# A change to a kernel

A Trainium2 kernel in Tile. Each change is traced through the code before it is run; then its result is given, and at the end why.

## The inputs

From the reference program:

~~~python
kernel_name = 'mk_seq_postln_d2_jaxref_r8_99f123'
~~~

The reference program's inputs, by name, type and shape:

~~~text
L0_attn_x: float32 [8, 256, 128]
L0_attn_W_dkv: float32 [128, 32]
L0_attn_W_uk: float32 [32, 512]
L0_attn_W_uv: float32 [32, 512]
L0_attn_W_dq: float32 [128, 64]
L0_attn_W_uq: float32 [64, 512]
L0_attn_W_qr: float32 [64, 256]
L0_attn_W_kr: float32 [128, 32]
L0_attn_W_out: float32 [512, 128]
L0_attn_idx_wq: float32 [128, 256]
L0_attn_idx_wk: float32 [128, 64]
L0_attn_idx_w: float32 [4]
L0_attn_raw_delta: float32 [16]
L0_ffn_Wr: float32 [128, 8]
L0_ffn_br: float32 [8]
L0_ffn_W1: float32 [8, 128, 512]
L0_ffn_W2: float32 [8, 512, 128]
L1_attn_A: float32 [128, 16, 16]
L1_attn_Bp: float32 [128, 16]
L1_attn_Cp: float32 [128, 16]
L1_attn_Dp: float32 [128]
L1_attn_Wg: float32 [128, 128]
L1_attn_bg: float32 [128]
L1_attn_gamma: float32 [128]
L1_attn_beta: float32 [128]
L1_ffn_enc_W: float32 [128, 256]
L1_ffn_enc_b: float32 [256]
L1_ffn_s2c_W: float32 [256, 64]
L1_ffn_s2c_b: float32 [64]
L1_ffn_rW1: float32 [64, 64]
L1_ffn_rb1: float32 [64]
L1_ffn_rW2: float32 [64, 8]
L1_ffn_rb2: float32 [8]
L1_ffn_We1: float32 [8, 64, 128]
L1_ffn_be1: float32 [8, 128]
L1_ffn_We2: float32 [8, 128, 64]
L1_ffn_be2: float32 [8, 64]
L1_ffn_c2s_W: float32 [64, 256]
L1_ffn_c2s_b: float32 [256]
L1_ffn_dec_W: float32 [256, 128]
L1_ffn_dec_b: float32 [128]
L1_ffn_ln_g: float32 [128]
L1_ffn_ln_b: float32 [128]
~~~

## The kernel

This version passes the check below. Parts that the changes do not touch are left out, as marked.

~~~python
import math
from contextlib import ExitStack
from itertools import chain
import numpy as np
import concourse.bass as bass
import concourse.tile as tile
from concourse import mybir
from concourse._compat import with_exitstack
F32 = mybir.dt.float32
U32 = mybir.dt.uint32
I32 = mybir.dt.int32
U8 = mybir.dt.uint8
AF = mybir.ActivationFunctionType
ALU = mybir.AluOpType
AX = mybir.AxisListType
PSUM = bass.MemoryType.PSUM
DRAM = bass.MemoryType.DRAM
P = 128
B, L, D = 8, 256, 128
NT = B * L // P
CKV, CQ, NH, DH, DR = 32, 64, 8, 64, 32
HALF = DR // 2
NIH = 4
KTS, LW = 96, 64
KPAST = KTS - LW
TB0 = 32
WIN = LW + TB0
KEYS = WIN + KPAST
NWIN = (L - LW) // TB0
NEG = -1.0e30
GONE = -3.0e38
UNSEEN = -2.0e38
E0, FFN0 = 8, 512
NS = 16
H1, M1, E1 = 256, 64, 8
HE1 = H1 // 2
EPS = 1e-5
SCALE = (DH + DR) ** -0.5
TB1 = 64
NK = L // TB1
NIOTA = 24
LN_EXP = "natural_log_exp_and_others"
GELU = "gelu_and_others"
SIGMOID = "sigmoid_and_others"
GROUPS = ((0, 6), (6, 2))
KW = TB1 - 1 + L
DCH = 4
SOON = 48
UNITS = 3
HALVES = ((0, 0), (0, 1), (1, 0), (2, 0), (1, 1), (2, 1))
HK = 8 * KPAST
def shape_constants():
    ident = np.eye(P, dtype=np.float32)
    rev = np.ascontiguousarray(ident[::-1])
    def no(ok, out=NEG):
        return np.where(ok, 0.0, out).astype(np.float32)
# ... lines 57 to 65 left out
    first = np.tile(np.arange(8, 0, -1, dtype=np.float32), (P, 1))
    count = np.tile(np.arange(NIOTA, dtype=np.float32), (P, 1))
# ... lines 68 to 79 left out
    before = np.triu(np.ones((P, P), np.float32), 1)
    return {"c_eye": np.concatenate([ident, rev, before, np.ones((P, P), np.float32), *own_rows], 1).astype(np.float32), "c_masks": masks, "c_angles": angles, "c_angles_g": angles_g}
@with_exitstack
def tile_two_layers(ctx: ExitStack, tc: tile.TileContext, a: dict, out: bass.AP):
    nc = tc.nc
    const = ctx.enter_context(tc.tile_pool(name="const", bufs=1))
    big = ctx.enter_context(tc.tile_pool(name="big", bufs=1))
    dram = ctx.enter_context(tc.tile_pool(name="dram", bufs=1, space=DRAM))
    banks = ctx.enter_context(ExitStack())
    psum = banks.enter_context(tc.tile_pool(name="psum", bufs=2, space=PSUM))
    def ps(tag, name):
        return psum.tile([P, 512], F32, tag=tag, name=name, bufs={"e": 1, "x": 3}.get(tag))
    def cload(name, shape, src, eng=None, slow=False, pool=const):
        t = pool.tile(shape, F32, tag=name, name=name)
        if slow:
            with nc.allow_non_contiguous_dma(reason="small parameter"):
                (eng or nc.sync).dma_start(out=t, in_=src)
        else:
            (eng or nc.sync).dma_start(out=t, in_=src)
        return t
    def row(name, src, n, pool=const):
        return cload(name, [1, n], src.rearrange("(o n) -> o n", o=1), pool=pool)
    def column(name, src, n, pool=const):
        return cload(name, [n, 1], src.rearrange("(n o) -> n o", o=1), slow=True, pool=pool)
    def spread(name, src, n, pool=const):
        return cload(name, [P, n], src.partition_broadcast(P), pool=pool)
    lw = ctx.enter_context(tc.tile_pool(name="lw", bufs=1))
    work = ctx.enter_context(tc.tile_pool(name="work", bufs=2))
    during = ctx.enter_context(ExitStack())
    att = during.enter_context(tc.tile_pool(name="att", bufs=2))
    asking = ctx.enter_context(ExitStack())
    ask = asking.enter_context(tc.tile_pool(name="ask", bufs=2))
    prepared = ctx.enter_context(ExitStack())
    prep = prepared.enter_context(tc.tile_pool(name="prep", bufs=1, side="right"))
# ... lines 114 to 118 left out
    dl = prep.tile([P, HALF + 1], F32, name="dl")
# ... lines 120 to 126 left out
    x = big.tile([P, NT, D], F32, name="x")
    nc.sync.dma_start(out=x[:, 0:2, :], in_=x_src[:, 0:2, :])
    eye = const.tile([P, 4 * P], F32, name="eye")
    ident, rev, before, every = (eye[:, u * P : (u + 1) * P] for u in range(4))
    eyes = att.tile([P, 4, P], F32, name="eyes", bufs=1)
# ... lines 132 to 135 left out
    masks = const.tile([P, edges[5]], F32, name="masks")
    m_ia, m_ib, first8, count, own = (masks[:, u:v] for u, v in zip(edges[:5], edges[1:6]))
    allowed = [att.tile([P, 8 * KEYS], F32, name=f"allowed{f}", bufs=1) for f in range(2)]
    nc.sync.dma_start(out=masks, in_=a["c_masks"][:, : edges[5]])
    ang = prep.tile([P, 2, 4, HALF], F32, name="ang")
# ... lines 141 to 143 left out
    wki = const.tile([P, 2 * DH], F32, name="wki")
    nc.scalar.dma_start(out=wki[:, 0:DH], in_=a["L0_attn_idx_wk"])
    nc.scalar.dma_start(out=wki[:, DH : 2 * DH], in_=a["L0_attn_idx_wk"])
    wkv = const.tile([P, 64], F32, name="wkv")
    nc.scalar.dma_start(out=wkv[:, 0:32], in_=a["L0_attn_W_kr"])
    nc.scalar.dma_start(out=wkv[:, 32:64], in_=a["L0_attn_W_dkv"])
    wuq = prep.tile([CQ, NH * DH], F32, name="wuq")
    nc.scalar.dma_start(out=wuq, in_=a["L0_attn_W_uq"])
    wuk = prep.tile([CKV, NH * DH], F32, name="wuk")
    nc.scalar.dma_start(out=wuk, in_=a["L0_attn_W_uk"])
    wdq = cload("wdq", [P, CQ], a["L0_attn_W_dq"])
    wq_all = const.tile([CQ, 512], F32, name="wq_all")
    nc.sync.dma_start(out=wq_all[:, 0:256], in_=a["L0_attn_W_qr"])
    ag = prep.tile([P, UNITS, 2, 2, HK], F32, name="ag")
# ... lines 158 to 165 left out
    eps = const.tile([P, 1], F32, name="eps")
    nc.vector.memset(eps, EPS)
    ones = const.tile([1, P], F32, name="ones")
    nc.vector.memset(ones, 1.0)
    minus_half = const.tile([P, NT], F32, name="minus_half")
    nc.vector.memset(minus_half, -0.5)
    zero = const.tile([P, D], F32, name="zero")
    nc.vector.memset(zero, 0.0)
    half_pi = prep.tile([P, 1], F32, name="half_pi")
    nc.vector.memset(half_pi, math.pi / 2)
    xgr = big.tile([P, TB1, NK, B], F32, name="xgr")
    tables = [dram.tile([L, CKV], F32, tag=f"table{b}", name=f"table{b}") for b in range(B)]
    lists = [dram.tile([192, KPAST], U8, tag=f"list{b}", name=f"list{b}") for b in range(B)]
    kpad = dram.tile([D, KW], F32, tag="kpad", name="kpad")
    onehot = const.tile([P, NT, E0], F32, name="onehot")
    best_prob = const.tile([P, NT], F32, name="best_prob")
    place = const.tile([P, NT], F32, name="place")
    places = const.tile([P, NT], U32, name="places")
    sorted_in = [dram.tile([(2 * n * E0 + E0 - 1) * P, D], F32, tag=f"in{b}", name=f"sorted_in{b}") for b, n in GROUPS]
    sorted_out = [dram.tile([(2 * n + E0 - 1) * P, D], F32, tag=f"out{b}", name=f"sorted_out{b}") for b, n in GROUPS]
    bases = []
    for k, (_, nb) in enumerate(GROUPS):
        bases.append(const.tile([P, E0], F32, name=f"base{k}"))
    qbds = [att.tile([P, 2, 4, NH, TB0], F32, tag=f"qbd{f}", name=f"qbd{f}", bufs=1) for f in range(2)]
    qws = [att.tile([2 * DR, 4, NH, TB0], F32, tag=f"qw{f}", name=f"qw{f}", bufs=1) for f in range(2)]
# ... lines 191 to 194 left out
    sg = prep.tile([P, HALF + 1], F32, name="sg")
    nc.vector.reciprocal(sg, dl)
    sh, ch, sd, cd = (prep.tile([P, HALF + 1], F32, name=name) for name in ("sh", "ch", "sd", "cd"))
# ... lines 198 to 200 left out
    cs = const.tile([P, 4, 4, HALF], F32, name="cs")
    cg = ask.tile([P, UNITS, 2, 2, HK], F32, name="cg", bufs=1)
    wql = wq_all[:, 256:512].rearrange("p (q r c) -> p q r c", q=NH // 2, r=2)
    wuvo = const.tile([P, 2, D], F32, name="wuvo")
    wgT = const.tile([P, D], F32, name="wgT")
    wr = lw.tile([P, E0], F32, name="wr")
    br = lw.tile([P, E0], F32, name="br")
    bg = lw.tile([P, D], F32, name="bg")
    def heads_on_partitions(w, n, name):
        t = prep.tile([P, NH // 2, n], F32, name=name)
        pt = ps("x", name + "_ps")
        for q in range(NH // 2):
            nc.tensor.transpose(pt[:, q * n : (q + 1) * n], w[:, q * P : (q + 1) * P], ident[:n, :n])
        yield
        nc.vector.tensor_copy(t.rearrange("p q n -> p (q n)"), pt[:, : NH // 2 * n])
        return t
    angled, clear = set(), set()
    def angles_of_gathered(u):
        cdp, sdp = cd[:, HALF:], sd[:, HALF:]
        for v in range(2):
            tg = prep.tile([P, 2, HK], F32, tag="tg", name=f"tg{u}_{v}", bufs=2)
            nc.vector.tensor_scalar_mul(tg, ag[:, u, :, 1 - v, :], sdp)
            nc.vector.scalar_tensor_tensor(
                cg[:, u, :, v, :], ag[:, u, :, v, :], cdp, tg, ALU.mult, ALU.add if v else ALU.subtract
            )
            yield
        angled.add(u)
    def preparation():
# ... lines 229 to 231 left out
        u1, u2, v1, v2 = (prep.tile([P, 4, HALF], F32, name=name) for name in ("u1", "u2", "v1", "v2"))
# ... lines 233 to 255 left out
    def further_preparation():
        nc.sync.dma_start(out=eye[:, P : 4 * P], in_=a["c_eye"][:, P : 4 * P])
        wuv = prep.tile([CKV, NH * DH], F32, name="wuv")
        nc.sync.dma_start(out=wuv, in_=a["L0_attn_W_uv"])
        wout = prep.tile([P, NH // 2, D], F32, name="wout")
        nc.sync.dma_start(out=wout, in_=a["L0_attn_W_out"].rearrange("(q p) e -> p q e", p=P))
        nc.sync.dma_start(out=x[:, 4:NT, :], in_=x_src[:, 4:NT, :])
        wg = prep.tile([P, D], F32, name="wg")
# ... lines 264 to 289 left out
        for k, (_, nb) in enumerate(GROUPS):
# ... lines 291 to 293 left out
    def cleared():
        for k, t in enumerate(sorted_in):
            n = t.shape[0] // P
            tv = t.rearrange("(p n) d -> p n d", p=P)
            for n0 in range(0, n, 4):
                m = min(4, n - n0)
                nc.sync.dma_start(out=tv[:, n0 : n0 + m, :], in_=zero.unsqueeze(1).to_broadcast([P, m, D]))
                yield
            clear.add(k)
    def transposed(src, name):
        n = src.shape[1]
        pt = ps("t", name + "_ps")
        for f in range(n):
            nc.tensor.transpose(pt[:, f * P : (f + 1) * P], src[:, f, :], ident)
        t = work.tile([P, 4 * P] if n > 2 else [P, 2 * P], F32, tag=f"xT{n}", name=name, bufs=4)
        nc.scalar.copy(t[:, : n * P], pt[:, : n * P])
        return t
    def transposed_steps(src, name, tag="x", copy=None):
        n = src.shape[1]
        pt = ps(tag, name + "_ps")
        for f in range(n):
            nc.tensor.transpose(pt[:, f * P : (f + 1) * P], src[:, f, :], ident)
        yield
        t = work.tile([P, 2 * P], F32, tag=f"xT{n}", name=name, bufs=4)
        (copy or nc.scalar.copy)(t[:, : n * P], pt[:, : n * P])
        yield
        return t
    def finish(steps):
        for _ in steps:
            pass
    def moments(src, n, tag):
        st = work.tile([P, n, 6], F32, tag=tag + "_st", name=tag + "_st")
        mv = work.tile([P, n, 2], F32, tag=tag + "_mv", name=tag + "_mv")
        for f in range(n):
            nc.vector.bn_stats(st[:, f, :], src[:, f, :])
        for f in range(n):
            nc.vector.bn_aggr(mv[:, f, :], st[:, f, :])
        return mv
    def normalised(dst, src, n, tag, on_pool=False):
        mv = moments(src, n, tag)
        rs = work.tile([P, n], F32, tag=tag + "_rs", name=tag + "_rs")
        if on_pool:
            ve = work.tile([P, n], F32, tag=tag + "_ve", name=tag + "_ve")
            nc.vector.tensor_scalar_add(ve, mv[:, :, 1], EPS)
            nc.gpsimd.tensor_tensor(rs, ve, minus_half[:, :n], ALU.pow)
        else:
            nc.scalar.activation(rs, mv[:, :, 1], AF.Ln, bias=eps)
            nc.scalar.activation(rs, rs, AF.Exp, scale=-0.5)
        for f in range(n):
            nc.vector.tensor_scalar(dst[:, f, :], src[:, f, :], mv[:, f, 0:1], rs[:, f : f + 1], ALU.subtract, ALU.mult)
    def normalised_steps(dst, src, n, tag):
        mv = moments(src, n, tag)
        yield
        rs = work.tile([P, n], F32, tag=tag + "_rs", name=tag + "_rs")
        nc.scalar.activation(rs, mv[:, :, 1], AF.Ln, bias=eps)
        nc.scalar.activation(rs, rs, AF.Exp, scale=-0.5)
        yield
        for f in range(n):
            nc.vector.tensor_scalar(dst[:, f, :], src[:, f, :], mv[:, f, 0:1], rs[:, f : f + 1], ALU.subtract, ALU.mult)
        yield
    def rotated(dst, src, tmp, table, n):
        nc.vector.tensor_mul(tmp[..., 0:HALF], src[..., HALF:DR], table[2])
        nc.vector.tensor_mul(tmp[..., HALF:DR], src[..., 0:HALF], table[3])
        yield
        nc.vector.tensor_mul(dst, src, table[0])
        yield
        nc.vector.tensor_add(dst, dst, tmp)
    def angle_table(at, shape):
        n = len(at)
        whole = cs[:, at[0] : at[0] + n].rearrange("p v u i -> p v (u i)")
        def over(t):
            return t.unsqueeze(2).to_broadcast(shape + [t.shape[-1]])
        return {
            0: over(whole[:, :, 0:DR]),
            2: over(whole[:, :, DR : DR + HALF]),
            3: over(whole[:, :, DR + HALF : 2 * DR]),
        }
    def picked(b, st):
        xb = x[:, 2 * b : 2 * b + 2, :]
# ... lines 373 to 382 left out
        qiT = ask.tile([P, 2, L], F32, tag="qiT", name=f"qiT_{b}", bufs=1)
        nc.scalar.copy(qiT.rearrange("p c t -> p (c t)"), pq)
        kiT = ask.tile([P, L], F32, tag="kiT", name=f"kiT_{b}", bufs=1)
        nc.scalar.copy(kiT, pk[:, :L])
        tab = att.tile([P, 2, 4, DR], F32, tag="tab", name=f"tab_{b}", bufs=3)
# ... lines 388 to 390 left out
        ak = ask.tile([P, 2, DR], F32, tag="ak", name=f"ak_{b}")
# ... lines 392 to 402 left out
        win = att.tile([WIN, NWIN, CKV], F32, tag="win", name=f"win_{b}", bufs=3)
# ... lines 404 to 406 left out
        def best(t0, n, m, f):
# ... lines 408 to 417 left out
            sc = ask.tile([P, 2, 2, 192], F32, tag="isc", name=f"isc_{b}_{t0}", bufs=1)
# ... lines 419 to 423 left out
            cur = ask.tile([P, 192], F32, tag="cur0", name=f"cur_{b}_{t0}")
# ... lines 425 to 430 left out
            top = ask.tile([P, KPAST], F32, tag="top", name=f"top_{b}_{t0}")
            idx = ask.tile([P, KPAST], U32, tag="idx", name=f"idx_{b}_{t0}")
            for r in range(KPAST // 8):
# ... lines 434 to 436 left out
                if r + 1 < KPAST // 8:
                    nxt = ask.tile([P, 192], F32, tag=f"cur{(r + 1) % 2}", name=f"cur_{b}_{t0}_{r}")
# ... lines 439 to 441 left out
            idxs = ask.tile([P, KPAST], U8, tag="idxs", name=f"idxs_{b}_{t0}")
# ... lines 443 to 446 left out
            for u in range((t0 - 64) // 64, (t0 - 64 + n) // 64):
                m = KTS if u == 0 else P
                ib = ask.tile([P, 16, 4 * KPAST], U8, tag=f"idxb{u}", name=f"idxb_{b}_{u}", bufs=1)
# ... lines 450 to 460 left out
    def gathered(b, st, halves):
        tab = st["tab"]
        def chosen(u, h):
            hot = []
            for k in range(2 if u == 2 else 1):
                m = (KTS if u == 0 else P, 64)[k]
                t = ask.tile([P, 2, 4, 4 * KPAST], F32, tag="hot", name=f"hot_{b}_{u}_{h}_{k}", bufs=3)
# ... lines 468 to 475 left out
        def rows_of(pt, c, hot):
            for k, m, t in hot:
                for i in range(4):
                    nc.tensor.matmul(
                        pt[DR * i : DR * (i + 1), :], tab[:m, k, c, :], t[:m, :, i, :],
                        start=k == 0, stop=k == len(hot) - 1,
                    )
        def turned(u, h, pm):
            t1 = ask.tile([P, 2, HK], F32, tag="gtmp", name=f"gtmp_{b}_{u}_{h}")
            nc.vector.tensor_mul(t1.rearrange("p v k -> p (v k)"), pm, cg[:, u, h].rearrange("p v k -> p (v k)"))
            return t1
        def complete(u, h, t1, pl):
            kg = att.tile([P, 2, 8, KPAST], F32, tag="kg", name=f"kg_{b}_{u}_{h}", bufs=7)
            kgf = kg.rearrange("p k q r -> p k (q r)")
            rows = att.tile([P, 8, CKV], F32, tag="rows", name=f"rows_{b}_{u}_{h}", bufs=7)
            nc.scalar.copy(kgf[:, 1], pl[:, :HK])
            nc.vector.transpose(out=rows.rearrange("p q c -> p (q c)"), in_=pl[:, :HK])
            nc.gpsimd.tensor_tensor(kgf[:, 0], t1[:, 0], t1[:, 1], ALU.add)
            gathers.append((st, u, h))
            st["kg", u, h] = kg, rows
# ... lines 496 to 517 left out
    def asked(b, st):
        xT, tab = st["xT"], st["tab"]
        tmk = ask.tile([P, 2, 1, DR], F32, tag="tmk", name=f"tmk_{b}")
# ... lines 521 to 524 left out
        cqT = ask.tile([CQ, 2, 4, TB0], F32, tag="cqT", name=f"cqT_{b}", bufs=1)
        nc.vector.tensor_copy(cqT, pc[:CQ, :L].rearrange("p (f q a) -> p f a q", f=2, a=4))
        yield
        kst = att.tile([2 * DR, L], F32, tag="kst", name=f"kst_{b}")
# ... lines 529 to 536 left out
        qd = att.tile([P, 2, 2, NH, TB0], F32, tag="qd", name=f"qd_{b}", bufs=1)
        ab = ask.tile([P, 2, NH, DR], F32, tag="rtmp", name=f"ab_{b}", bufs=1)
        mu = ask.tile([P, 2, NH, DR], F32, tag="mu", name=f"mu_{b}", bufs=1)
# ... lines 540 to 554 left out
        tmp = ask.tile([P, 2, NH, DR], F32, tag="rtmp", name=f"rtmp_{b}", bufs=1)
        qr = ask.tile([P, 2, NH, DR], F32, tag="qr", name=f"qr_{b}", bufs=1)
# ... lines 557 to 564 left out
    def as_weights(st, f):
        for i in range(4):
            rows = slice(TB0 * i, TB0 * (i + 1))
            nc.sync.dma_start(out=qbds[f][rows, :, i], in_=st["qd"][rows, f])
            for k in range(2):
                nc.sync.dma_start(out=qws[f][DR * k : DR * (k + 1), i], in_=st["qd"][rows, f, k])
    def placed(st, f):
        for i in range(4):
            copy = nc.scalar.copy if i < 2 else nc.vector.tensor_copy
            rows = slice(TB0 * i, TB0 * (i + 1))
            for k in range(2):
                copy(qws[f][DR * k : DR * (k + 1), i], st["qd"][rows, f, k])
            copy(qbds[f][rows, :, i], st["qd"][rows, f])
    class Group:
        def __init__(self, b, f, g, st):
            self.b, self.f, self.g, self.st = b, f, g, st
            self.name = f"{b}_{f}_{g}"
            self.fours = [self.four(j) for j in range(4)]
        def four(self, j):
            f, g, st = self.f, self.g, self.st
            kg, rows = st["kg", j // 2 + 1 if f else 0, g // 4]
            i = 4 * (j % 2) + g % 4
            return max(0, 4 * f + j - 2), kg[:, :, i, :], rows[:, i, :]
        def scores(self):
            f, g, st = self.f, self.g, self.st
            s = ps("s", f"s_{self.name}")
            for j, (w, _, _) in enumerate(self.fours):
                nc.tensor.matmul(
# ... lines 593 to 603 left out
            self.sm = att.tile([P, KEYS], F32, tag="sm", name=f"sm_{self.name}")
            self.stat = att.tile([P, 4], F32, tag="stat", name=f"stat_{self.name}", bufs=4)
# ... lines 606 to 609 left out
        def exponentials(self):
            nc.scalar.activation(
                self.sm, self.sm, AF.Exp, bias=self.stat[:, 0:1], scale=-1.0, accum_out=self.stat[:, 1:2]
            )
        def weights(self):
            nc.vector.reciprocal(self.stat[:, 2:3], self.stat[:, 1:2])
            self.en = att.tile([P, KEYS], F32, tag="en", name=f"en_{self.name}", bufs=3)
            nc.scalar.activation(self.en, self.sm, AF.Copy, scale=self.stat[:, 2:3])
        def turned(self):
            pe = ps("e", f"pe_{self.name}")
            for k in range(2):
                for i in range(4):
                    rows = slice(TB0 * i, TB0 * (i + 1))
                    nc.tensor.matmul(
                        pe[rows, k * P : (k + 1) * P], self.en[:, WIN:KEYS] if k else self.en[:, rows],
                        own_rows[i] if k else ident, start=True, stop=True,
                    )
            self.eT = att.tile([P, 2, P], F32, tag="eT", name=f"eT_{self.name}", bufs=3)
            nc.scalar.copy(self.eT.rearrange("p k t -> p (k t)"), pe[:, 0 : 2 * P])
        def latents(self):
            g, st = self.g, self.st
            if g == 0:
                st["po"] = ps("o", f"pav_{self.name}")
            for k in range(2):
                for j, (w, _, rows) in enumerate(self.fours):
                    js = slice(TB0 * j, TB0 * (j + 1))
                    nc.tensor.matmul(
                        st["po"][js, TB0 * g : TB0 * (g + 1)], rows if k else st["win"][:, w, :], self.eT[: P if k else WIN, k, js],
                        start=k == 0, stop=k == 1,
                    )
            if g % 4 == 3:
                for u in (1, 2) if self.f else (0,):
                    st["done", u, g // 4] = True
    def projected(b, f, st):
        if f == 0:
            st["x1p"] = work.tile([P, 2, D], F32, tag="x1p", name=f"x1p_{b}")
        x1p, po = st["x1p"], st["po"]
        olt = work.tile([P, NH, CKV], F32, tag="olt", name=f"olt_{b}_{f}")
        nc.vector.transpose(out=olt, in_=po[:, : TB0 * 8].rearrange("p (t h) -> p h t", h=NH))
        yield
        yield
        pt = ps("x", f"polT_{b}_{f}")
        for k in range(2):
            nc.tensor.transpose(pt[:, k * P : (k + 1) * P], olt[:, 4 * k : 4 * (k + 1), :].rearrange("p h c -> p (h c)"), ident)
        yield
        olT = work.tile([P, 2, P], F32, tag="olT", name=f"olT_{b}_{f}")
        nc.scalar.copy(olT.rearrange("p k t -> p (k t)"), pt[:, : 2 * P])
        yield
        yield
        pp = ps("o", f"pproj_{b}_{f}")
        for k in range(2):
            nc.tensor.matmul(pp[:, :D], olT[:, k, :], wuvo[:, k, :], start=k == 0, stop=k == 1)
        yield
        nc.vector.tensor_add(x1p[:, f, :], pp[:, :D], x[:, 2 * b + f, :])
        if f:
            yield
            yield from normalised_steps(x[:, 2 * b : 2 * b + 2, :], x1p, 2, "ln1")
            st["normed"] = True
            yield from routed0(b)
    def first_best(dst, val, n, top, tag):
        nc.vector.tensor_reduce(top, val, AX.X, ALU.max)
        nc.vector.tensor_tensor(dst, val, top.unsqueeze(2).to_broadcast([P, n, 8]), ALU.is_equal)
        nc.vector.tensor_mul(dst, dst, first8.unsqueeze(1).to_broadcast([P, n, 8]))
        lead = work.tile([P, n], F32, tag=tag + "_lead", name=tag + "_lead")
        nc.vector.tensor_reduce(lead, dst, AX.X, ALU.max)
        nc.vector.tensor_tensor(dst, dst, lead.unsqueeze(2).to_broadcast([P, n, 8]), ALU.is_equal)
    def routed0(b):
        k = next(k for k, (b0, nb) in enumerate(GROUPS) if b0 <= b < b0 + nb)
        ts = slice(2 * b, 2 * b + 2)
        x1T = yield from transposed_steps(x[:, ts, :], f"x1T_{b}")
        pr = ps("x", f"prt_{b}")
        for f in range(2):
            fs = slice(f * E0, (f + 1) * E0)
            nc.tensor.matmul(pr[:, fs], x1T[:, f * P : (f + 1) * P], wr, start=True, stop=True)
        yield
        rt = work.tile([P, 2, E0], F32, tag="rt", name=f"rt_{b}")
# ... lines 686 to 692 left out
        route = work.tile([P, 2, E0], F32, tag="route", name=f"route_{b}")
# ... lines 694 to 698 left out
        ohf = oh.rearrange("p t e -> p (t e)")
        pc = ps("x", f"pcount_{b}")
        nc.tensor.matmul(pc[:, : 2 * E0], before, ohf, start=True, stop=True)
        nc.tensor.matmul(pc[:, 2 * E0 : 4 * E0], every, ohf, start=True, stop=True)
        yield
        rank, cnt = (pc[:, u * 2 * E0 : (u + 1) * 2 * E0].rearrange("p (t e) -> p t e", e=E0) for u in range(2))
        base, at = bases[k], work.tile([P, 2, E0], F32, tag="mat", name=f"mat_{b}")
# ... lines 706 to 711 left out
        nc.vector.tensor_copy(places[:, ts], place[:, ts])
        while k not in clear:
            yield
        for f in range(2):
# ... lines 716 to 719 left out
            )
        state[b]["placed"] = True
        yield
    def listed(k, t0, nt, ns):
        used = work.tile([P, E0], F32, tag="mused", name=f"mused_{k}", bufs=1)
        ends = work.tile([P, E0], F32, tag="mends", name=f"mends_{k}", bufs=1)
        rows = work.tile([P, NIOTA], F32, tag="mrows", name=f"mrows_{k}", bufs=1)
        more = work.tile([P, E0, nt], F32, tag=f"mmore{k}", name=f"mmore_{k}", bufs=1)
        own = work.tile([P, E0], F32, tag="mown", name=f"mown_{k}", bufs=1)
# ... lines 729 to 741 left out
        past = work.tile([P, ns, E0], F32, tag=f"mpast{k}", name=f"mpast_{k}", bufs=1)
        whose = work.tile([P, ns, 2], F32, tag=f"mwhose{k}", name=f"mwhose_{k}", bufs=1)
# ... lines 744 to 755 left out
        expert = work.tile([P, ns, 2], I32, tag=f"mexpert{k}", name=f"mexpert_{k}", bufs=1)
        nc.vector.tensor_copy(expert, whose)
        yield
        less = work.tile([P, E0], F32, tag="mless", name=f"mless_{k}", bufs=1)
# ... lines 760 to 762 left out
        at = work.tile([P, nt, E0], F32, tag=f"mless{k}", name=f"mlesst_{k}", bufs=1)
        nc.vector.tensor_mul(at, onehot[:, t0 : t0 + nt, :], less.unsqueeze(1).to_broadcast([P, nt, E0]))
        short = work.tile([P, nt], F32, tag=f"mshort{k}", name=f"mshort_{k}", bufs=1)
        nc.vector.tensor_reduce(short, at, AX.X, ALU.add)
        nc.vector.scalar_tensor_tensor(short, short, float(P), place[:, t0 : t0 + nt], ALU.mult, ALU.add)
        shorti = work.tile([P, nt], U32, tag=f"mshorti{k}", name=f"mshorti_{k}", bufs=1)
# ... lines 769 to 772 left out
    def experts(k):
        b0, nb = GROUPS[k]
        t0, nt = 2 * b0, 2 * nb
        ns = nt + E0 - 1
        while not ex:
            yield
        expert, short = yield from listed(k, t0, nt, ns)
        alone = k == len(GROUPS) - 1
        xss = {}
        def number(i, u, most):
            return nc.values_load(
                expert[0:1, i, u : u + 1], engines=(engines.SP,), min_val=0, max_val=most,
                skip_runtime_bounds_check_because="counts of comparisons and sums of them, bounded by the shapes",
            )
        def rows(i):
            for v in range(i, min(i + 2, ns)):
                r = number(v, 1, sorted_in[k].shape[0] - P)
                xss[v] = ex[0].tile([P, D], F32, tag="mxs", name=f"mxs_{k}_{v}", bufs=6)
                nc.sync.dma_start(out=xss[v], in_=sorted_in[k][bass.ds(r, P), :])
        def loaded(i):
            e = number(i, 0, E0 - 1)
            w1 = ex[0].tile([P, FFN0], F32, tag="w1", name=f"w1_{k}_{i}", bufs=4)
            nc.sync.dma_start(out=w1, in_=a["L0_ffn_W1"][bass.ds(e, 1)].rearrange("e p f -> p (e f)"))
            w2 = ex[0].tile([P, FFN0 // P, D], F32, tag="w2", name=f"w2_{k}_{i}", bufs=4)
            nc.sync.dma_start(out=w2, in_=a["L0_ffn_W2"][bass.ds(e, 1)].rearrange("e (c p) d -> p (e c) d", p=P))
            return i, w1, w2
        def on_features(i, now):
            pt = ps("e" if alone else "x", f"pmxT_{k}_{i}")
            for u, (i_, _, _) in enumerate(now):
                nc.tensor.transpose(pt[:, u * P : (u + 1) * P], xss.pop(i_), ident)
            yield
            xsT = ex[0].tile([P, 2 * P], F32, tag="mxsT", name=f"mxsT_{k}_{i}", bufs=2)
            nc.vector.tensor_copy(xsT[:, : len(now) * P], pt[:, : len(now) * P])
            return xsT
        def stored(i, n, py):
            ys = ex[0].tile([P, 2, D], F32, tag="mys", name=f"mys_{k}_{i}")
            nc.vector.tensor_copy(ys[:, :n].rearrange("p u d -> p (u d)"), py[:, : n * D])
            nc.sync.dma_start(
                out=sorted_out[k][i * P : (i + n) * P, :].rearrange("(u p) d -> p u d", p=P), in_=ys[:, :n]
            )
        def two(i):
            return [loaded(v) for v in range(i, min(i + 2, ns))]
        if not alone:
            rows(0)
        now = two(0)
        if alone:
            rows(0)
        rows(2)
        if alone:
            state[B - 1]["listed"] = True
        for _ in range(3):
            yield
        xsT = yield from on_features(0, now)
        yield
        def hidden(i, now, xsT):
            ph = [ps("x", f"ph_{k}_{i}_{u}") for u in range(len(now))]
            for u, (_, w1, _) in enumerate(now):
                for c in range(FFN0 // P):
                    cs_ = slice(c * P, (c + 1) * P)
                    nc.tensor.matmul(ph[u][:, cs_], w1[:, cs_], xsT[:, u * P : (u + 1) * P], start=True, stop=True)
            return ph
        def gelus(i, ph):
            hT = [ex[0].tile([P, FFN0 // P, P], F32, tag="hT", name=f"hT_{k}_{i}_{u}", bufs=4) for u in range(len(ph))]
            for u, p in enumerate(ph):
                nc.scalar.activation(hT[u].rearrange("p c t -> p (c t)"), p, AF.Gelu)
            if not alone:
                nc.scalar.preload_act_table_set(LN_EXP)
            return hT
        def summed(i, now, hT):
            py = ps("o" if alone else "x", f"py_{k}_{i}")
            for u, (_, _, w2) in enumerate(now):
                for c in range(FFN0 // P):
                    nc.tensor.matmul(
                        py[:, u * D : (u + 1) * D], hT[u][:, c, :], w2[:, c, :], start=c == 0, stop=c == FFN0 // P - 1
                    )
            return i, len(now), py
        last = before_ = None
        for i in range(0, ns, 2):
            ph = hidden(i, now, xsT)
            if last:
                stored(*last)
                last = None
            if not alone:
                ahead = two(i + 2)
                rows(i + 4)
                yield
                hT = gelus(i, ph)
                if ahead:
                    xsT = yield from on_features(i + 2, ahead)
                else:
                    yield
                last = summed(i, now, hT)
                yield
            else:
                if before_:
                    last = summed(*before_)
                ahead = two(i + 2)
                rows(i + 4)
                if len(ahead) < 2:
                    state[B - 1]["loaded"] = True
                before_ = i, now, gelus(i, ph)
                if ahead:
                    xsT = yield from on_features(i + 2, ahead)
                yield
            now = ahead
        if alone:
            stored(*last)
            last = summed(*before_)
# ... lines 881 to 883 left out
        if alone:
            state[B - 1]["ended"] = True
        for b in range(b0, b0 + nb):
            back = returned(b, k, short[:, 2 * (b - b0) : 2 * (b - b0) + 2])
            if alone:
                next(back)
                sides.append((back, 1))
            else:
                if b - b0 < 3:
                    next(back)
                waiting.append((back, 1))
    waiting = []
    def returned(b, k, row):
        back = work.tile([P, 2, D], F32, tag="mback", name=f"mback_{b}", bufs=3)
        for f in range(2):
            nc.gpsimd.indirect_dma_start(
                out=back[:, f, :], out_offset=None, in_=sorted_out[k][:],
                in_offset=bass.IndirectOffsetOnAxis(ap=row[:, f : f + 1], axis=0),
            )
        yield
        yield
        acc = work.tile([P, 2, D], F32, tag="acc", name=f"acc_{b}")
        for f in range(2):
            t = 2 * b + f
            nc.vector.scalar_tensor_tensor(
                acc[:, f, :], back[:, f, :], best_prob[:, t : t + 1], x[:, t, :], ALU.mult, ALU.add
            )
        mv = moments(acc, 2, "ln2")
        rs = work.tile([P, 2], F32, tag="ln2_rs", name=f"ln2_rs_{b}")
        nc.vector.tensor_scalar_add(rs, mv[:, :, 1], EPS)
        yield
        nc.gpsimd.tensor_tensor(rs, rs, minus_half[:, :2], ALU.pow)
        yield
        for f in range(2):
            nc.vector.tensor_scalar(
                x[:, 2 * b + f, :], acc[:, f, :], mv[:, f, 0:1], rs[:, f : f + 1], ALU.subtract, ALU.mult
            )
        yield
        yield from gated(b)
    def gated(b):
        xb = x[:, 2 * b : 2 * b + 2, :]
        x2T = yield from transposed_steps(xb, f"x2T_{b}", tag=tags["gate"])
        pg = ps(tags["gate"], f"pg_{b}")
        for f in range(2):
            fs = slice(f * D, (f + 1) * D)
            nc.tensor.matmul(pg[:, fs], x2T[:, f * P : (f + 1) * P], wgT, start=True, stop=True)
        yield
        gt = work.tile([P, 2, D], F32, tag="gt", name=f"gt_{b}")
        gtf = gt.rearrange("p f d -> p (f d)")
        nc.vector.tensor_tensor(
            gt, pg[:, : 2 * D].rearrange("p (f d) -> p f d", d=D), bg.unsqueeze(1).to_broadcast([P, 2, D]), ALU.add
        )
        nc.scalar.activation(gtf, gtf, AF.Tanh, scale=0.5)
        yield
        sg = work.tile([P, 2, D], F32, tag="sgt", name=f"sgt_{b}")
        nc.vector.scalar_tensor_tensor(sg, gt, 1.0, xb, ALU.add, ALU.mult)
        yield
        pv = ps(tags["gate"], f"pv_{b}")
        for k in range(NK // 2):
            for r in range(2):
                rows = slice(TB1 * r, TB1 * (r + 1))
                nc.tensor.matmul(
                    pv[rows, 2 * TB1 * k : 2 * TB1 * (k + 1)], rev[:, P - TB1 * (k + 1) : P - TB1 * k], sg[:, :, rows],
                    start=True, stop=True,
                )
        yield
        nc.scalar.activation(
            xgr[:, :, :, b].rearrange("p d (f k) -> p k f d", f=2),
            pv[:, : NK * TB1].rearrange("p (k f d) -> p k f d", f=2, d=TB1), AF.Copy, scale=0.5,
        )
    def response():
        with tc.tile_pool(name="resp", bufs=1, side="right") as rp:
            nn = NS * NS
            amat = rp.tile([P, NS, NS], F32, name="amat")
            nc.sync.dma_start(out=amat, in_=a["L1_attn_A"])
            w = rp.tile([P, NS, NS], F32, name="wresp")
            nc.sync.dma_start(out=w[:, 0, :], in_=a["L1_attn_Bp"])
            u = rp.tile([P, NS, NS], F32, name="uresp")
            nc.sync.dma_start(out=u[:, 0, :], in_=a["L1_attn_Cp"])
            dp = rp.tile([P, 1], F32, name="dp")
            with nc.allow_non_contiguous_dma(reason="small parameter"):
                nc.sync.dma_start(out=dp, in_=a["L1_attn_Dp"].rearrange("(d o) -> d o", o=1))
            kt = rp.tile([P, KW], F32, name="kt")
            nc.vector.memset(kt, 0.0)
            def times(dst, x, y, n):
                last = None
                for n0 in range(0, n, 4):
                    rows = slice(n0, min(n0 + 4, n))
                    k = rows.stop - n0
                    t = rp.tile([P, 4, NS, NS], F32, tag="tmp", name="tmp", bufs=2)
# ... lines 974 to 985 left out
            while n < NS:
                yield from times(w[:, n : 2 * n, :], w[:, 0:n, :], power, n)
                sq = rp.tile([P, NS, NS], F32, tag=f"pow{n}", name=f"pow{n}")
                yield from times(sq, power, power, NS)
                power, n = sq, 2 * n
            for i in range(NS - 1):
                t = rp.tile([P, NS, NS], F32, tag="tmu", name="tmu")
# ... lines 993 to 995 left out
                nc.vector.tensor_reduce(u[:, i + 1, :], t, AX.X, ALU.add)
            yield from times(kt[:, TB1 - 1 : KW].rearrange("p (s t) -> p s t", t=NS), u, w.rearrange("p t n -> p n t"), NS)
            nc.vector.tensor_scalar(kt[:, TB1 - 1 : TB1], kt[:, TB1 - 1 : TB1], dp, 1.0, ALU.add, ALU.add)
            nc.sync.dma_start(out=kpad, in_=kt)
        ex.append(ctx.enter_context(tc.tile_pool(name="ex", bufs=2, side="right")))
    def toeplitz(first, t, end):
        kb = kpad[:]
        for d0 in range(first, end, DCH):
            for r in range(2):
                nc.sync.dma_start(
                    out=t[TB1 * r : TB1 * (r + 1), d0 - first : d0 - first + DCH, :],
                    in_=bass.AP(
                        tensor=kb.tensor, offset=kb.offset + (TB1 * r + d0) * KW, ap=[[1, TB1], [KW, DCH], [1, L]]
                    ),
                )
            yield
    toep = []
    soon = ctx.enter_context(ExitStack())
    def toeplitz_soon():
        asking.close()
        first = soon.enter_context(tc.tile_pool(name="soon", bufs=1, side="right"))
        toep.append((0, first.tile([P, SOON, L], F32, name="toep0")))
        sides.append((chain(range(8), toeplitz(*toep[0], SOON)), 1))
    state = [{} for _ in range(B)]
    groups = [(b, f, g) for b in range(B) for f in range(2) for g in range(8)]
    sides, ticks, tags = [], [0], {"gate": "x"}
    def tick():
        ticks[0] += 1
        for side in list(sides):
            if ticks[0] % side[1] == 0 and next(side[0], sides) is sides:
                sides.remove(side)
    def beginning(steps, every_=1):
        sides.append((steps, every_))
        yield
    def unready(b, f, g):
        st = state[b]
        return "kst" not in st or any(("kg", u, g // 4) not in st for u in ((1, 2) if f else (0,)))
    sides.append((picked(0, state[0]), 1))
    for _ in range(3):
        tick()
    sides.append((chain(preparation(), asked(0, state[0])), 1))
    while unready(0, 0, 0):
        tick()
    sides.append((chain(further_preparation(), beginning(response(), 1)), 1))
    late = [None, None, None]
    for n in range(len(groups) + 3):
        now = None
        if n < len(groups):
            b, f, g = groups[n]
            for k in range(1, B):
                if n == max(0, 16 * k - 22):
                    sides.append((picked(k, state[k]), 1))
            if (f, g) == (0, 5) and b + 1 < B:
                sides.append((asked(b + 1, state[b + 1]), 1))
            if (f, g) == (0, 1):
                as_weights(state[b], 1)
            while unready(b, f, g):
                tick()
            if b == B - 1 and not toep and not unready(b, 1, 7) and not unready(b, 1, 0):
                toeplitz_soon()
            now = Group(b, f, g, state[b])
            now.scores()
        third, second, _ = late
        if second:
            second.turned()
        if third:
            third.latents()
            if third.g == 7:
                then = [experts(k) for k, (b0, nb) in enumerate(GROUPS) if (b0 + nb - 1, 1) == (third.b, third.f)]
                ending = chain(projected(third.b, third.f, state[third.b]), *then)
                if n < len(groups) + 2:
                    sides.append((ending, 1))
        if now:
            now.exponentials()
# ... lines 1070 to 1075 left out
    tw = ctx.enter_context(tc.tile_pool(name="tw", bufs=1))
    conv = ctx.enter_context(ExitStack())
    cp = conv.enter_context(tc.tile_pool(name="conv", bufs=1, side="right"))
    toep.append((SOON, cp.tile([P, TB1 - SOON, L], F32, name="toep1")))
    finish(toeplitz(*toep[1], TB1))
    gamma, beta, lng, lnb = (tw.tile([P, D], F32, name=name) for name in ("gamma", "beta", "lng", "lnb"))
    encw = tw.tile([P, H1], F32, name="encw")
    encb, c2sb = (tw.tile([P, 2], F32, name=name) for name in ("encb", "c2sb"))
    s2cw = tw.tile([P, 2, 2, M1], F32, name="s2cw")
    s2cb = tw.tile([P, 1], F32, name="s2cb")
    we1 = tw.tile([P, E1 // 2, HE1], F32, name="we1")
    c2sw = tw.tile([P, H1], F32, name="c2sw")
    rw1 = tw.tile([P, 64], F32, name="rw1")
    rb1 = tw.tile([P, 1], F32, name="rb1")
    rw2 = tw.tile([P, E1], F32, name="rw2")
    rb2 = tw.tile([P, E1], F32, name="rb2")
    be1 = tw.tile([HE1, E1], F32, name="be1")
    we2 = tw.tile([HE1, E1, M1], F32, name="we2")
    be2 = tw.tile([E1, M1], F32, name="be2")
    decw = tw.tile([P, 2, D], F32, name="decw")
    decb = tw.tile([P, D], F32, name="decb")
# ... lines 1097 to 1123 left out
    for _ in range(5):
        next(loads)
    tags["gate"] = "s"
    def step(most):
        for steps in [ending] + [side[0] for side in sides[:most]]:
            if next(steps, sides) is sides:
                sides[:] = [side for side in sides if side[0] is not steps]
    while "placed" not in state[B - 1]:
        next(ending)
    nc.scalar.preload_act_table_set(GELU)
    sides.extend(waiting)
    while "listed" not in state[B - 1]:
        step(1)
    while "loaded" not in state[B - 1]:
        step(3)
    while "ended" not in state[B - 1] or sides:
        step(3)
        next(loads, None)
# ... lines 1142 to 1144 left out
    psum = banks.enter_context(tc.tile_pool(name="psum_conv", bufs=2, space=PSUM))
    y = tw.tile([P, NT, D], F32, name="y")
    yv = y.rearrange("p (b f) d -> p f d b", f=2)
    pick = tw.tile([P, NK, DCH * B], F32, name="pick")
# ... lines 1149 to 1151 left out
    def responses(w):
        py = [ps("os"[r], f"pconv_{w}_{r}") for r in range(2)]
        for u in range(2):
            for q in range(DCH):
# ... lines 1156 to 1162 left out
        ys = cp.tile([P, 2, 2 * L], F32, tag="ys", name=f"ys_{w}", bufs=2)
        for r in range(2):
            (nc.vector.tensor_copy if r % 2 else nc.scalar.copy)(ys[:, r, :], py[r])
        return ys
    def added(w, ys):
        pz = ps("t", f"padd_{w}")
        for k in range(NK):
            for i in range(4):
                r, u = divmod(i, 2)
                nc.tensor.matmul(
                    pz[32 * i : 32 * (i + 1), TB1 * k : L], pick[:, k, :], ys[:, r, u * L : (u + 1) * L - TB1 * k],
                    start=k == 0, stop=k == NK - 1,
                )
        zs = cp.tile([P, L], F32, tag="zs", name=f"zs_{w}", bufs=2)
        (nc.vector.tensor_copy if w % 2 else nc.scalar.copy)(zs, pz[:, :L])
        return zs
    def to_tokens(w, zs):
        pt = ps("m", f"pyT_{w}")
        for f in range(2):
            nc.tensor.transpose(pt[:, f * P : (f + 1) * P], zs[:, f * P : (f + 1) * P], ident)
        for f in range(2):
            (nc.vector.tensor_copy if f else nc.scalar.copy)(
                yv[:, f].rearrange("p (r d) b -> p r d b", r=2)[:, :, 2 * DCH * w : 2 * DCH * (w + 1), :],
                pt[:, f * P : (f + 1) * P].rearrange("p (r d b) -> p r d b", r=2, b=B),
            )
# ... lines 1188 to 1202 left out
    psum = ctx.enter_context(tc.tile_pool(name="psum_tail", bufs=1, space=PSUM))
    def bank(tag, name):
        return psum.tile([P, 512], F32, tag=tag, name=name, bufs={"h": 4, "r": 3, "pm": 1}[tag])
    work = ctx.enter_context(tc.tile_pool(name="tail", bufs=2))
    NB, TB = 4, 4
    nbe1 = tw.tile([HE1, E1], F32, name="nbe1")
    nc.vector.tensor_scalar_mul(nbe1, be1, -1.0)
    fixed = tw.tile([E1, M1], F32, name="fixed")
# ... lines 1211 to 1213 left out
    allf = tw.tile([E1, E1, M1], F32, name="allf")
# ... lines 1215 to 1219 left out
    gates_d = [dram.tile([E1, 512], F32, tag=f"gates{j}", name=f"gates{j}") for j in range(NB)]
    def spreads(src, tag, j):
        st = work.tile([P, TB, 6], F32, tag=tag + "_st", name=f"{tag}_st_{j}")
        mv = work.tile([P, TB, 2], F32, tag=tag + "_mv", name=f"{tag}_mv_{j}")
        rs = work.tile([P, TB], F32, tag=tag + "_rs", name=f"{tag}_rs_{j}")
        for f in range(TB):
            nc.vector.bn_stats(st[:, f, :], src[:, f, :])
        for f in range(TB):
            nc.vector.bn_aggr(mv[:, f, :], st[:, f, :])
        nc.vector.tensor_scalar_add(rs, mv[:, :, 1], EPS)
        nc.gpsimd.tensor_tensor(rs, rs, minus_half[:, :TB], ALU.pow)
        return mv, rs
    def with_residual(t, mv, rs, g, residual):
        for f in range(TB):
            nc.vector.scalar_tensor_tensor(t[:, f, :], t[:, f, :], mv[:, f, 0:1], g, ALU.subtract, ALU.mult)
        for f in range(TB):
            nc.vector.scalar_tensor_tensor(t[:, f, :], t[:, f, :], rs[:, f : f + 1], residual[:, f, :], ALU.mult, ALU.add)
    def shifts(mv, rs, tag, j):
        nb = work.tile([P, TB], F32, tag=tag + "_nb", name=f"{tag}_nb_{j}")
        nc.vector.scalar_tensor_tensor(nb, mv[:, :, 0], -1.0, rs, ALU.mult, ALU.mult)
        return nb
    def applied(dst, src, rs, nb):
        for f in range(TB):
            nc.scalar.activation(dst[:, f, :], src[:, f, :], AF.Identity, bias=nb[:, f : f + 1], scale=rs[:, f : f + 1])
    blocks = [{} for _ in range(NB)]
    def routed(j, st):
# ... lines 1246 to 1253 left out
        nb = shifts(mv, rs, "ln4", j)
# ... lines 1255 to 1261 left out
        x3T = work.tile([P, 512], F32, tag="x3T", name=f"x3T_{j}")
# ... lines 1263 to 1269 left out
        sp = work.tile([P, 2, 512], F32, tag="sp", name=f"enc_{j}")
# ... lines 1271 to 1279 left out
        cont = work.tile([P, 512], F32, tag="cont", name=f"cont_{j}", bufs=3)
# ... lines 1281 to 1287 left out
        r1 = work.tile([P, 2 * P], F32, tag="r1", name=f"r1_{j}")
# ... lines 1289 to 1298 left out
        lg = work.tile(full, F32, tag="lg", name=f"lg_{j}")
# ... lines 1300 to 1304 left out
        f1 = work.tile(full, F32, tag="f1", name=f"f1_{j}")
        f2 = work.tile(full, F32, tag="f2", name=f"f2_{j}")
        left = work.tile(full, F32, tag="left", name=f"left_{j}")
        g1 = work.tile([P, TB], F32, tag="g1", name=f"g1_{j}")
        g2 = work.tile([P, TB], F32, tag="g2", name=f"g2_{j}")
# ... lines 1310 to 1321 left out
        pg = bank("r", f"pgT_{j}")
# ... lines 1323 to 1325 left out
        gT = work.tile([E1, 512], F32, tag="gT", name=f"gT_{j}", bufs=3)
        nc.scalar.copy(gT, pg[:E1])
        nc.sync.dma_start(out=gates_d[j], in_=gT)
        gb = work.tile([P, E1, 512], F32, tag="gb", name=f"gb_{j}")
# ... lines 1330 to 1338 left out
    def mixed(j, st):
# ... lines 1340 to 1342 left out
        def hidden(h):
            ph = [bank("h", f"phe_{j}_{h}_{u}") for u in range(4)]
            for u in range(4):
                r, e2 = u % 2, 2 * h + u // 2
                rows = slice(r * M1, (r + 1) * M1)
                nc.tensor.matmul(ph[u], we1[rows, e2, :], cont[rows, :], start=True, stop=True)
            return ph
        def gated_by(h, ph):
            hg = work.tile([HE1, 4, 512], F32, tag="hg", name=f"hg_{j}_{h}")
            for u in range(4):
                e = 4 * h + u
                nc.vector.scalar_tensor_tensor(hg[:, u, :], ph[u], nbe1[:, e : e + 1], gb[:, e, :], ALU.max, ALU.mult)
            return hg
        def summed(h, hg):
            for u in range(4):
                rows = slice(u % 2 * M1, (u % 2 + 1) * M1)
                if h == 1 and u == 2:
                    for r in range(2):
                        toks = slice(r * 2 * P, (r + 1) * 2 * P)
                        nc.tensor.matmul(pm[r * M1 : (r + 1) * M1, toks], fixed, gT[:, toks], start=False, stop=False)
                nc.tensor.matmul(
                    pm[rows], we2[:, 4 * h + u, :], hg[:, u, :], start=h == 0 and u < 2, stop=h == 1 and u >= 2
                )
# ... lines 1366 to 1376 left out
        mixT = work.tile([P, 512], F32, tag="mixT", name=f"mixT_{j}")
# ... lines 1378 to 1383 left out
        sp = work.tile([P, 2, 512], F32, tag="sp", name=f"spk_{j}")
# ... lines 1385 to 1395 left out
        dec = work.tile([P, TB, D], F32, tag="dec", name=f"dec_{j}")
# ... lines 1397 to 1407 left out
        nb = shifts(mv, rs, "ln6", j)
        yield
        res = work.tile([P, TB, D], F32, tag="res", name=f"res_{j}")
        applied(res, dec, rs, nb)
        nc.sync.dma_start(out=out_v[:, ts, :], in_=res)
    def block(j):
        yield from routed(j, blocks[j])
        for _ in range(2):
            yield
        yield from mixed(j, blocks[j])
# ... lines 1418 to 1424 left out
_INS = [
# ... lines 1426 to 1433 left out
def kernel(**inputs):
# ... lines 1435 to 1439 left out
    for name, v in given.items():
        arrays[f"in_{name}_dram"] = v
        args[name] = nc.dram_tensor(f"in_{name}_dram", v.shape, mybir.dt.from_np(v.dtype), kind="ExternalInput").ap()
    out = nc.dram_tensor("out_0_dram", (B, L, D), F32, kind="ExternalOutput").ap()
# ... lines 1444 to 1448 left out
~~~

## The check

Each version is built for the chip and then run in the instruction-level simulator with its race detector on. The run must end, and the outputs must be finite and agree with the reference within bounds. A version can fail by a data race, a semaphore race, a deadlock, NaN or inf, wrong values, a read of memory that it has not written, or a refusal by the build. The simulator fills memory that was never written with NaN and refuses most reads of bytes that still belong to an earlier tile. Tile gives a tile its slot at its first write; tiles of one tag take their slots in the order in which the code first writes them, while other ready work may be reordered; a deadlock over slots is found when the kernel is built. The race detector takes semaphore waits and drains, with what follows from them, as order. Queue order serves between TensorE's matmuls and transposes, except in the row-tile case below; on another engine it does not order a compute instruction's write after an earlier compute instruction's read, whatever the distance. It also counts as data races, when nothing orders them, two engines on one PSUM bank and 32-partition quadrant, reads included; two matmuls from different row tiles of one tiling mode into one bank and quadrant; and two Pool instructions in which different Q7 cores both read or both write the same 16 partitions, the cores being counted from each operand's start partition. A wait on an engine's compute instruction covers its earlier compute instructions. Most reads of SBUF or PSUM bytes last written under another tensor's name are refused, padding included.

## Change 1, to the kernel above

~~~diff
--- before.py
+++ after.py
@@ -887,11 +887,15 @@
             back = returned(b, k, short[:, 2 * (b - b0) : 2 * (b - b0) + 2])
             if alone:
                 next(back)
-                sides.append((back, 1))
+                state[b]["back"] = back
             else:
                 if b - b0 < 3:
                     next(back)
                 waiting.append((back, 1))
+        if alone:
+            while sides:
+                yield
+            sides.extend((state[b]["back"], 1) for b in range(b0, b0 + nb))
     waiting = []
     def returned(b, k, row):
         back = work.tile([P, 2, D], F32, tag="mback", name=f"mback_{b}", bufs=3)
@@ -922,8 +926,9 @@
         yield from gated(b)
     def gated(b):
         xb = x[:, 2 * b : 2 * b + 2, :]
-        x2T = yield from transposed_steps(xb, f"x2T_{b}", tag=tags["gate"])
-        pg = ps(tags["gate"], f"pg_{b}")
+        tag = "x" if b == B - 1 else tags["gate"]
+        x2T = yield from transposed_steps(xb, f"x2T_{b}", tag=tag)
+        pg = ps(tag, f"pg_{b}")
         for f in range(2):
             fs = slice(f * D, (f + 1) * D)
             nc.tensor.matmul(pg[:, fs], x2T[:, f * P : (f + 1) * P], wgT, start=True, stop=True)
@@ -938,7 +943,7 @@
         sg = work.tile([P, 2, D], F32, tag="sgt", name=f"sgt_{b}")
         nc.vector.scalar_tensor_tensor(sg, gt, 1.0, xb, ALU.add, ALU.mult)
         yield
-        pv = ps(tags["gate"], f"pv_{b}")
+        pv = ps(tag, f"pv_{b}")
         for k in range(NK // 2):
             for r in range(2):
                 rows = slice(TB1 * r, TB1 * (r + 1))
~~~

### Trace

1. The diff in order.
   - Hunk 1, in `experts`, `alone` arm: `sides.append((back, 1))` becomes `state[b]["back"] = back`. After the loop over batches comes `while sides: yield`, then `sides.extend(...)` with the two stored generators. It touches the list `sides` and, through the generators, `mback`, `acc`, `x` and `xgr`.
   - Hunk 2, in `gated`: a local `tag`, `"x"` when `b == B - 1`, else `tags["gate"]`, chooses the PSUM tag for `x2T_{b}_ps` and `pg`.
   - Hunk 3: `pv` takes the same local `tag`.

2. Hunk 2 and 3 operands. `ps` gives `[P, 512]` F32, 2048 bytes per partition, one bank, with 3 slots for tag "x". The tag changes which slots serve batch 7, not any shape. `transposed_steps` writes its tile before `pg` is written, `pg` before `pv`, and each is read by a ScalarE or VectorE instruction that frees it. With three slots, three sequential tiles of one batch need not wait for one another's slots while no other tile of the tag holds one. `x2T` still goes through `work` under tag `xT2`. The engines reading PSUM are ScalarE and VectorE, which the Trainium skill allows. In addition `on_features` uses "e" when `alone`, and only `hidden` takes "x" there, two at a time, both read by `gelus`. That closes the tag change on the printed lines.

3. A pool question: does `gated` for batch 7 read `tag` before assignment? It is set at the generator's first entry, before any use, and persists across yields. Closed.

4. Hunk 1, who is batch 6 and 7. `GROUPS = ((0, 6), (6, 2))`, so `experts(1)` has b0 = 6, nb = 2, nt = 4, ns = 4 + 8 - 1 = 11, `alone` true. For b = 6 and 7, `next(back)` runs `returned` to its first yield: the two gathers into `mback_6` and `mback_7`. Everything after (`acc`, the second normalisation into `x`, `gated`, the write of `xgr[:, :, :, b]`) now depends on the later `sides.extend`.

5. Who advances `experts(1)`? It is the tail of the last `ending` chain. For the last group the loop index is `len(groups) + 2`, so `if n < len(groups) + 2` keeps it out of `sides`. It is driven by `next(ending)` and by `step`, whose list is `[ending] + [side[0] for side in sides[:most]]`: `ending` first, the sides after it.

6. The driving loop is `while "ended" not in state[B - 1] or sides: step(3); next(loads, None)`. `state[B - 1]["ended"] = True` is set before the batch loop and before the new `while sides: yield`. Question: is `sides` already empty at that moment? If it is, the new wait falls through at once and the extend is executed in the same call.

7. Count of work in `sides`. `sides.extend(waiting)` adds six generators, batches 0 to 5. Three were advanced once by `if b - b0 < 3: next(back)`. The remaining yields in `returned` are: the second one after the gathers, one after `rs` add, one after the power, one after the normalisation; in `gated` two inside `transposed_steps`, then one each after `pg`, `gt`, `sg` and `pv`. That is 10 yields, and an eleventh `next` ends the generator. Batches 0 to 2 need 11 calls each, batches 3 to 5 need 12. Total 33 + 36 = 69 calls.

8. Count of calls made before "ended". From the step that sets "listed": three yields, one in `on_features`, one more, so 5. Trips i = 0, 2, 4, 6 give two yields each, 8. Trip i = 8 gives two; its `ahead = two(10)` has length 1, so "loaded" is set there. Trip i = 10 has an empty `ahead` and one yield. After "listed", the 16th call of `ending` reaches "ended" if the left-out lines 881 to 883 do not yield. Fifteen full steps of at most three sides precede that call: at most 45 calls. The earlier `step(1)` phase adds one call per yield inside `listed`, partly left out. About 24 such yields would be needed to reach 69; only one is printed, so an empty list here is unlikely.

9. So the wait is entered with `sides` nonempty. Trip by trip: a step calls `ending`, which sees `sides` nonempty and yields; then up to three sides advance. On the last trip with one side left, `ending` is called first, tests `while sides`, finds one entry, and yields. Then the remaining side ends, `next(steps, sides) is sides` holds, and the list is rebuilt empty. The step returns.

10. Loop test after that: "ended" is present, `sides` is empty, so the condition is false and the loop exits. No further `next(ending)` follows in the printed lines, and `sides.extend((state[b]["back"], 1) ...)` is never reached. The same holds if the last two or three sides end in one step, since `ending` always precedes them. In the earlier code the two generators entered `sides` in the same call that set "ended", so the loop kept running. Lines 1142 to 1144 are left out and nothing can be assumed of them.

11. Consequence. Batches 6 and 7 never run past their gathers. `mback_6` and `mback_7` are written and never read, which frees their slots and blocks nothing. `x` for tiles 12 to 15 stays at the first normalisation, finite. `xgr` is allocated in `big` with `bufs=1`, and the only printed writer is the `nc.scalar.activation` on `xgr[:, :, :, b]` at the end of `gated`. Columns b = 6 and 7 in the innermost dimension are never written.

12. Who reads them? `yv` is laid out with all eight batches, `pick` has `DCH * B` columns, and `to_tokens` writes every `b` from a 32-row block per channel group of 4 x 8. The matmuls of `responses`, partly left out, must supply those 32 rows from the eight batches, so they read bytes of `xgr` that no instruction wrote. In the simulator such memory holds NaN.

13. Other candidates. The later extend, had it run, would race nothing on the printed lines. Tile orders the accesses that are traced, and no semaphore or DRAM access is added. No cycle over slots arises from hunk 1, since code is only dropped.

14. Weighing. The scheduling fault of steps 9 to 11 is fixed at trace time and the same on every schedule, provided `sides` is nonempty at "ended". The forecast is a read of never-written `xgr` columns in the second layer's convolution, with NaN as its symptom. The remaining doubt is the left-out yields and lines 1142 to 1144.

Verdict before the run: it reads memory that it has not written, or goes out of bounds (chance of passing: 10 in 100).

### Result

The version read memory that it had not written, or went out of bounds.

~~~text
RuntimeError: Attempt to read data for sbuf tensor xgr_134 (id: 28) accessed memory that's partially uninitialized
~~~

## Trying a fix

Steps 9 to 11 found it: xgr_134 is xgr, whose columns 6 and 7 stay unwritten because "ended" precedes the new wait. The flag must follow sides.extend, so the printed driving loop calls ending once more after sides empties; left-out lines need no change.

~~~diff
--- before.py
+++ after.py
@@ -882,6 +882,4 @@
             nc.scalar.preload_act_table_set(SIGMOID)
         stored(*last)
-        if alone:
-            state[B - 1]["ended"] = True
         for b in range(b0, b0 + nb):
             back = returned(b, k, short[:, 2 * (b - b0) : 2 * (b - b0) + 2])
@@ -897,4 +895,5 @@
                 yield
             sides.extend((state[b]["back"], 1) for b in range(b0, b0 + nb))
+            state[B - 1]["ended"] = True
     waiting = []
     def returned(b, k, row):
~~~

With sides empty and "ended" still absent, step(3) enters ending again, which extends sides and then sets the flag; the loop drains both generators, so gated writes xgr columns 6 and 7. The two run together, batch 6 on "s" and batch 7 on "x", within acc, gt and sgt at two slots each. More trips only call next(loads, None). The doubt is in left-out lines, where a second fault could have been hidden behind the first. Chance of passing: 90 in 100.

The patched version passed the check.

The run confirms the repair in the simulator; the patched version was not run on a chip. Setting the flag after `sides.extend(...)` cures the fault: both generators now run to their end, and no order is added beyond the wait that the change itself asked for. Nothing of the change is given up. The driving loop's condition was another place to mend. That left-out lines need no change was a guess, which the pass bears out.

## Why change 1 failed

The deciding rule is in the code: `while "ended" not in state[B - 1] or sides:` resumes `ending` only while one of its two conditions holds, so work that `ending` queues after both have lapsed is never traced. Before the change `sides.append((back, 1))` ran in the same call that set the flag, so `sides` was nonempty at the next test.

A chip would be harmed too (not run): nothing printed fills those columns, and the convolution would use whatever the memory held.

The trace in hindsight. The forecast was right. Steps 9 and 10 decided it, and step 11 carried it to the unwritten columns. The 69 calls of step 7 recount correctly. In step 14 the symptom missed: the run stopped with an error at the read of `xgr`, and no NaN was reported.

Step 8 rested on left-out lines. The failing run and the pass after moving the flag together bear out that `sides` was nonempty at "ended". They also show that the lines left out after the loop did not run the two generators to their end before `xgr` was read; finishing `ending` alone would only have put them in `sides`. Step 12 rested partly on the left-out body of `responses`.

To carry over. When a change makes a generator wait for a list to empty before queueing more work, check that the driver still resumes the generator once the list is empty, for instance because its stop flag is set only after that queueing, and in which order the driver calls the generator and the list's members.
